# A change to a kernel

A Trainium2 kernel in raw Bass. Each change is traced through the code before it is run; then its result is given, and at the end why.

## The inputs

The reference program's inputs, by name, type and shape:

~~~text
L0_attn_x: float32 [2, 1024, 512]
L0_attn_Wu: float32 [512, 512]
L0_attn_bu: float32 [512]
L0_attn_Wv: float32 [512, 512]
L0_attn_bv: float32 [512]
L0_attn_Wg1: float32 [128, 512]
L0_attn_bg1: float32 [128]
L0_attn_Wg2: float32 [512, 128]
L0_attn_bg2: float32 [512]
L0_attn_conv_w: float32 [512, 1, 3]
L0_attn_conv_b: float32 [512]
L0_ffn_gate_weight: float32 [8, 512]
L0_ffn_wi: float32 [8, 512, 2048]
L0_ffn_wo: float32 [8, 2048, 512]
~~~

## The kernel

This version passes the check below. Parts that the changes do not touch are left out, as marked.

~~~python
from contextlib import ExitStack
import concourse.bass as bass
from concourse import mybir
ALU = mybir.AluOpType
ACT = mybir.ActivationFunctionType
F32 = mybir.dt.float32
F32R = mybir.dt.float32r
BF16 = mybir.dt.bfloat16
I32 = mybir.dt.int32
AX_X = mybir.AxisListType.X
P = 128
BATCH, SEQ, D = 2, 1024, 512
T = BATCH * SEQ
TILES = T // P
DC = D // P
E, INTER = 8, 2048
CAP = 320
SLOTS = E * CAP
# ... lines 19 to 25 stand in the diff
BATCHES = 2
SPLIT = (8, 12)
HALF_B = (12, 14)
VISITED = (2, 6)
MOST = 12
PAIR = 2
PAIRED = TILES // PAIR
RING_T = 8
RING_P = RING_T // PAIR
LT = 4
NW = len(WIDTHS)
# ... lines 37 to 41 left out
PAIRS = INTER // 512
HALF = 256
# ... lines 44 to 49 left out
ICS = HALF // P
# ... lines 51 to 58 left out
def build_kernel(nc, x, wuT, wvT, wg1T, wg2T, small_in, wi, wo, out):
# ... lines 60 to 63 left out
    with ExitStack() as ctx:
        base = (nc.sbuf_base + 31) // 32 * 32
        top = [base]
# ... lines 67 to 73 left out
        def put(name, shape, dt):
            t = at(name, shape, dt, top[0])
            top[0] += size(shape, dt)
            return t
# ... lines 78 to 87 left out
        ones = put("ones", [P, P], BF16)
# ... lines 89 to 92 left out
        fold = put("fold", [P, E], F32)
        mean_w = put("mean_w", [P, P], F32)
        gates = put("gates", [P, DC, STRIP], F32)
        small = put("small", [P, SMALL], F32)
        expo = put("expo", [P, TILES], F32)
        mv = put("mv", [P, TILES, 2], F32)
        var = put("var", [P, TILES], F32)
        neg_mean = put("neg_mean", [P, TILES], F32)
        facts = put("facts", [P, TILES, FACTS], F32)
        rstd, shift = facts[:, :, RSTD], facts[:, :, SHIFT]
# ... lines 103 to 108 stand in the diff
        table = put("table", [P, Q, FACTS], F32)
        away = put("away", [P, Q], F32)
        src = put("src", [P, Q], I32)
        dst = put("dst", [P, Q], I32)
        src_now = put("src_now", [P, 2, CHUNKS], I32)
        dst_now = put("dst_now", [P, 2, CHUNKS], I32)
        facts_now = put("facts_now", [P, 2, CHUNKS, FACTS], F32)
        carry = put("carry", [P, DC], F32)
        stats = put("stats", [P, GROUP, 6], F32)
        row_stats = put("row_stats", [P, TILES, 6], F32)
        one_col = put("one_col", [P, 1], F32)
        shared = top[0]
        raw_wi = [put(f"raw_wi{k}", [P, DC, UNIT], F32) for k in range(2)]
        raw_wo = [put(f"raw_wo{k}", [P, DC, UNIT], F32) for k in range(2)]
        wih = put("wih", [P, 2, DC, HALF], F32R)
        wil = put("wil", [P, 2, DC, HALF], F32R)
        woh = put("woh", [P, 2, ICS, D], F32R)
# ... lines 126 to 133 stand in the diff
        ffn_top = top[0]
        rows = [at(f"rows{k}", [P, CHUNKS, D], F32, a_xt + 20 * KB + k * size([P, CHUNKS, D], F32)) for k in range(2)]
        dn = at("dn", [P, CHUNKS, D], F32, a_xn)
        raw_u = [at(f"raw_u{k}", [P, DC, D], F32, a_xt + 8 * KB * k) for k in range(2)]
        raw_g1 = at("raw_g1", [P, DC, DH], F32, a_xt + 16 * KB)
        raw_g2 = at("raw_g2", [P, D], F32, a_xt + 18 * KB)
        top[0] = shared
        xT = put("xT", [P, DC, SEQ + 2], F32)
        glh = put("glh", [P, 2, DC, GT], F32R)
        a_xTt = top[0]
# ... lines 144 to 166 left out
        acc = [ctx.enter_context(nc.psum_tensor(f"acc{k}", [P, 512], F32)) for k in range(4)]
        psH = [ctx.enter_context(nc.psum_tensor(f"psH{k}", [P, 512], F32)) for k in range(2)]
        psT = [ctx.enter_context(nc.psum_tensor(f"psT{k}", [P, 512], F32)) for k in range(2)]
        ps_logitT = [acc[k][:, 0:PT] for k in (0, 1)]
        ps_logit = [acc[k][:, 0:MOST * E].rearrange("p (t e) -> p t e", e=E) for k in (2, 3)]
        ps_taken = acc[0][:, 0:E]
        ps_rank = [k[:, P:P + MOST * E].rearrange("p (t e) -> p t e", e=E) for k in (acc[2], psH[1])]
        ps_mean = acc[0][:, 0:E]
        ps_table = psH[0][:, 0:Q * FACTS].rearrange("p (f q) -> p q f", q=Q)
        def sem(name):
            return ctx.enter_context(nc.semaphore(name))
        class Layer:
            def __init__(self, n):
# ... lines 180 to 199 left out
                self.dn_done = sem(f"dn_done{n}")
                self.wi_in = [sem(f"wi_in{n}_{k}") for k in range(2)]
                self.wo_in = [sem(f"wo_in{n}_{k}") for k in range(2)]
                self.wi_hi = sem(f"wi_hi{n}")
                self.wi_lo = sem(f"wi_lo{n}")
                self.wo_hi = sem(f"wo_hi{n}")
                self.wo_lo = sem(f"wo_lo{n}")
                self.h_ready = sem(f"h_ready{n}")
                self.gelu_done = sem(f"gelu_done{n}")
                self.ht_hi = sem(f"ht_hi{n}")
# ... lines 210 to 216 stand in the diff
                self.outT_done = sem(f"outT_done{n}")
                self.out_dve = sem(f"out_dve{n}")
                self.kept = sem(f"kept{n}")
                self.res_out = sem(f"res_out{n}")
                self.last_T = sem(f"last_T{n}")
        layers = [Layer(0), Layer(1)]
        x_tile = [sem(f"x_tile{j}") for j in range(GROUP)]
        x_in = [sem(f"x_in{p}") for p in range(GROUP // PAIR, PAIRED)]
        small_loaded = sem("small_loaded")
        w_raw_in = sem("w_raw_in")
# ... lines 227 to 230 left out
        pool_const = sem("pool_const")
        banks_set = sem("banks_set")
# ... lines 233 to 268 left out
        TURNED = (acc[0], acc[1], psH[1], psH[0])
        HELD = [(2, psH[1]), (0, psT[0]), (1, psT[1])]
# ... lines 271 to 284 left out
        def _(sp):
# ... lines 286 to 291 left out
            def load_wi(s, e, u, k):
                sp.dma_start(raw_wi[k][:, :, :],
                             wi[bass.ds(e, 1), :, u * UNIT:(u + 1) * UNIT]
                             .rearrange("a (c p) i -> p (a c) i", p=P)).then_inc(s.wi_in[k], 16)
            def load_wo(s, e, u, k):
                sp.dma_start(raw_wo[k][:, :, :],
                             wo[bass.ds(e, 1), u * UNIT:(u + 1) * UNIT, :]
                             .rearrange("a (c p) d -> p (a c) d", p=P)).then_inc(s.wo_in[k], 16)
            for n, s in enumerate(layers):
# ... lines 301 to 353 left out
        def _(pool):
            pool.memset(ones[:, :], 1.0).then_inc(pool_const, 1)
            pool.memset(ident[:, :], 0.0).then_inc(pool_const, 1)
            pool.memset(tri[:, :], 1.0).then_inc(pool_const, 1)
            pool.memset(mean_w[:, :], 1.0 / D).then_inc(pool_const, 1)
            pool.memset(expo[:, :], -0.5).then_inc(pool_const, 1)
            pool.wait_ge(pool_const, 5)
            pool.affine_select(out=ident[:, :], in_=ident[:, :], compare_op=ALU.not_equal, fill=1.0,
                               base=0, pattern=[[-1, P]], channel_multiplier=1).then_inc(pool_const, 1)
            pool.affine_select(out=tri[:, :], in_=tri[:, :], compare_op=ALU.is_ge, fill=0.0,
                               base=0, pattern=[[1, P]], channel_multiplier=-1).then_inc(pool_const, 1)
            pool.iota(desc[:, :, :], [[0, MOST], [-1, E]], base=E, channel_multiplier=0,
                      allow_small_or_imprecise_dtypes=True).then_inc(pool_const, 1)
            pool.iota(facts[:, :, ROW1], [[P, TILES]], base=1, channel_multiplier=1,
                      allow_small_or_imprecise_dtypes=True).then_inc(pool_const, 1)
            pool.iota(lanes[:, :], [[1, P]], base=1, channel_multiplier=0,
                      allow_small_or_imprecise_dtypes=True).then_inc(pool_const, 1)
            pool.iota(places[:, :], [[1, Q]], base=-Q, channel_multiplier=0,
# ... lines 372 to 379 stand in the diff
                pool.wait_ge(rstd_sem, 2 * g + 1)
                pool.tensor_tensor(shift[:, q], neg_mean[:, q], rstd[:, q], ALU.mult).then_inc(rstd_sem, 1)
            def spread_facts(b, s):
                pool.wait_ge(s.place_done, b + 1)
                q = tiles_of(layers.index(s), b)
                end = HALF_B[layers.index(s)] if b else q.stop
                for t in range(q.start, end, LT):
                    r = slice(t, min(t + LT, end))
                    each = [P, r.stop - r.start, FACTS, Q]
                    pool.tensor_tensor(at_facts[:, r], at_place[:, r, :].unsqueeze(2).to_broadcast(each),
                                       facts[:, r, :].unsqueeze(3).to_broadcast(each),
                                       ALU.mult).then_inc(s.facts_pool, 1)
            def gather(e, a, source, s):
                pool.wait_ge(s.src_set, e + 1)
                if not isinstance(e, int):
                    pool.sem_inc(may_send, 1)
                for k in range(CHUNKS):
                    pool.indirect_dma_start(rows[a][:, k, :], None, source,
                                            bass.IndirectOffsetOnAxis(ap=src_now[:, a, k:k + 1], axis=0)
                                            ).then_inc(gathered[a][k], 16)
            s0 = layers[0]
            for n, s in enumerate(layers):
# ... lines 402 to 422 left out
                def expert(e, a, more, s=s, source=source, target=target):
                    for i, (k, _) in enumerate(HELD):
                        m = ROWS[k]
                        pool.wait_ge(s.out_dve, 3 + 3 * e + i + 1)
                        if not isinstance(e, int):
                            pool.sem_inc(may_send, 1)
                        pool.indirect_dma_start(target[:, :],
                                                bass.IndirectOffsetOnAxis(ap=dst_now[0:m, a, k:k + 1], axis=0),
# ... lines 431 to 433 left out
                        gather(e + 2, a, source, s)
                with pool.Fori(0, E // 2 - 1) as h:
                    for a in range(2):
                        expert(2 * h + a, a, True)
                for a in range(2):
                    expert(E - 2 + a, a, False)
        @block.scalar
        def _(act):
            copy = ACT.Copy
            for j in (1, 3):
# ... lines 444 to 450 stand in the diff
                        ins = act.activation(xn[:, t, :], xt[:, t, :], ACT.Identity,
                                             bias=shift[:, t:t + 1], scale=rstd[:, t:t + 1])
                    ins.then_inc(xn_sem, 1)
                def copy_tiles(p, s=s):
                    if p >= RING_P:
                        act.wait_ge(s.logits_done, p - RING_P + 1)
                    for t in range(PAIR * p, PAIR * p + PAIR):
                        act.wait_ge(s.xT_done, t + 1)
                        act.activation(xTt[:, t % RING_T, :], psT[t % 2][:, :], copy).then_inc(s.xT_copied, 1)
                def copy_logits(p, s=s):
# ... lines 461 to 463 left out
                    act.activation(lgT[:, p % 2, :], ps_logitT[p % 2], copy).then_inc(s.lgT_copied, 1)
# ... lines 465 to 494 left out
                def wi_split(e, step, s=s):
# ... lines 496 to 498 left out
                    act.wait_ge(s.h_ready, ICS * STEPS * e + ICS * (step + 1))
                    act.activation(wih[:, step % 2, :, :],
                                   raw_wi[k][:, :, (step % 2) * HALF:(step % 2 + 1) * HALF],
                                   copy).then_inc(s.wi_hi, 1)
                def wo_split(e, step, s=s):
                    k = (step // 2) % 2
                    if step % 2 == 0:
                        act.wait_ge(s.wo_in[k], 32 * e + 16 * (step // 4 + 1))
                        act.wait_ge(s.mm2a_done, PAIRS * e + step // 2 + 1)
                    else:
                        act.wait_ge(s.acc_done, DC * (PAIRS * e + step // 2 + 1))
                    act.activation(woh[:, step % 2, :, :],
                                   raw_wo[k][:, (step % 2) * ICS:(step % 2 + 1) * ICS, :],
                                   copy).then_inc(s.wo_hi, 1)
                def tokens(e, c, s=s):
                    act.wait_ge(s.tokT_done, DC * e + c + 1)
                    act.activation(dth[:, c, :], TURNED[c][:, 0:CAP], copy).then_inc(s.dt_hi, 1)
                base = 16 * (E // 2) * n
                def norm_rows(e, h, a, k, first=False, s=s, base=base):
                    act.wait_ge(s.now_set, e + 1)
                    act.wait_ge(gathered[a][k], base + 16 * h + 16)
# ... lines 520 to 531 left out
                def gelus(e, step, s=s):
                    act.wait_ge(s.ht_lo, STEPS * e + step + 1)
                    for j in range(ICS):
                        ic = ICS * step + j
                        act.wait_ge(s.h_ready, 2 * ICS + ICS * STEPS * e + ic + 1)
                        act.activation(gel[:, step % 2, j, :], psH[j][:, 0:CAP],
                                       ACT.Gelu).then_inc(s.gelu_done, 1)
                def mixer_weights(i):
                    if i == 0:
                        act.wait_ge(w_raw_in, 64)
                        act.activation(wg1[0][:, :, :], raw_g1[:, :, :], copy).then_inc(g_hi, 1)
                        act.activation(wg2[0][:, :], raw_g2[:, :], copy).then_inc(g_hi, 1)
                    for step in (2 * i, 2 * i + 1):
                        k, c = divmod(step, DC)
                        act.activation((wu, wv)[k][0][:, c, :], raw_u[k][:, c, :], copy).then_inc(uv_hi, 1)
                def expert(h, side, last, s=s):
                    e = 2 * h + side
                    for i in range(PAIRS):
# ... lines 550 to 553 left out
                            wi_split(e, a + 2)
                        gelus(e, b)
                        if not last or b + 2 < STEPS:
                            wi_split(e, b + 2)
                        if not last:
                            for k in ((), (), (0, 1), (2,))[i]:
                                norm_rows(e + 1, h + side, 1 - side, k)
                        if last and s is layers[0]:
                            mixer_weights(i)
                        if not last or a + 2 < STEPS:
# ... lines 564 to 570 stand in the diff
                with act.Fori(0, E // 2 - 1) as h:
                    for a in range(2):
                        expert(h, a, False)
                expert(E // 2 - 1, 0, False)
                expert(E // 2 - 1, 1, True)
                if n == 1:
                    break
                nxt = layers[1]
                def place(g):
                    return 1 + (g % 2) * GT
                def round_xT(g, c):
                    act.activation(xTh[g % 2][:, c, :], xT[:, c, place(g):place(g) + GT], copy).then_inc(n_xTh, 1)
                def take_xT(g):
# ... lines 584 to 589 left out
                    for c in range(DC):
                        act.wait_ge(n_T, DC * g + c + 1)
                        act.activation(xT[:, c, place(g):place(g) + GT], psT[c % 2][:, :], copy).then_inc(n_xT, 1)
# ... lines 593 to 604 left out
                def relu(g):
# ... lines 606 to 608 left out
                    act.activation(hid[:, :], acc[i_h(g) % 4][:, :], ACT.Relu,
                                   bias=small[:, BG10:BG10 + 1]).then_inc(a_h, 1)
                def glob_hi(i):
# ... lines 612 to 615 left out
                    act.activation(glh[:, g % 2, c, :], vg[c % 2][:, :], copy).then_inc(a_glh, 1)
# ... lines 617 to 625 left out
                for g in range(GROUPS):
                    more = g + 1 < GROUPS
                    for c in range(DC):
# ... lines 629 to 632 left out
                        act.activation(gate[:, :], acc[i_gate(g, c) % 4][:, :], ACT.Sigmoid,
# ... lines 634 to 655 left out
        def _(dve):
            seq = [0]
            def then(ins):
                ins.then_inc(dve_seq, 1)
                seq[0] += 1
            def settle():
                dve.wait_ge(dve_seq, seq[0])
            def lo(out, full, hi):
                return dve.tensor_tensor(out, full, hi.bitcast(F32), ALU.subtract)
            def moments(g, var_sem, loaded):
                for j in range(GROUP):
                    if loaded and (j == 0 or loaded[j] is not loaded[j - 1]):
                        dve.wait_ge(loaded[j], 16)
                    then(dve.bn_stats(stats[:, j, :], xt[:, g * GROUP + j, :]))
                spread(g, var_sem)
            def spread(g, var_sem):
                q = slice(g * GROUP, (g + 1) * GROUP)
                settle()
                for j in range(GROUP):
                    then(dve.bn_aggr(mv[:, g * GROUP + j, :], stats[:, j, :]))
                settle()
                then(dve.tensor_scalar(neg_mean[:, q], mv[:, q, 0], -1.0, None, ALU.mult))
                settle()
                dve.tensor_scalar(var[:, q], mv[:, q, 1], EPS, None, ALU.add).then_inc(var_sem, 1)
            def norm_half(rstd_sem, xn0_sem):
                dve.wait_ge(rstd_sem, 1)
                for t in range(GROUP // 2, GROUP):
                    ins = dve.tensor_scalar(xn[:, t, :], xt[:, t, :], mv[:, t, 0:1], rstd[:, t:t + 1],
                                            ALU.subtract, ALU.mult)
                ins.then_inc(xn0_sem, 1)
            def tile_stats(t, loaded=None):
                if loaded:
                    dve.wait_ge(loaded, 16)
                then(dve.bn_stats(row_stats[:, t, :], xt[:, t, :]))
            def batch_moments(b, s):
                q = tiles_of(layers.index(s), b)
                settle()
                for t in range(q.start, q.stop):
                    then(dve.bn_aggr(mv[:, t, :], row_stats[:, t, :]))
                settle()
                then(dve.tensor_scalar(neg_mean[:, q], mv[:, q, 0], -1.0, None, ALU.mult))
                settle()
                dve.tensor_scalar(var[:, q], mv[:, q, 1], EPS, None, ALU.add).then_inc(s.var_done, 1)
            def choose(b, s):
                if b == 0:
                    dve.wait_ge(pool_const, 9)
# ... lines 702 to 706 left out
                then(dve.tensor_reduce(most, logit, AX_X, ALU.max))
                settle()
                then(dve.tensor_tensor(r8[:, q, :], logit, most.unsqueeze(2).to_broadcast(each), ALU.is_equal))
                then(dve.tensor_tensor(sel[:, q], logit, most.unsqueeze(2).to_broadcast(each), ALU.subtract))
                settle()
                then(dve.tensor_tensor(r8[:, q, :], r8[:, q, :], desc[:, 0:m, :], ALU.mult))
                settle()
                then(dve.tensor_reduce(first, r8[:, q, :], AX_X, ALU.max))
                settle()
# ... lines 716 to 718 left out
                dve.tensor_tensor(sel[:, q], sel[:, q], rstd[:, q].unsqueeze(2).to_broadcast(each), ALU.mult
                                  ).then_inc(s.diff_done, 1)
            def place(b, s):
# ... lines 722 to 725 left out
                dve.tensor_tensor(r8[:, q, :], ps_rank[b][:, 0:m, :], ohb[:, q], ALU.mult).then_inc(s.rank_used, 1)
                dve.wait_ge(s.exp_done, b + 1)
                then(dve.tensor_reduce(t8[:, 6, q], sel[:, q], AX_X, ALU.add))
                dve.wait_ge(s.rank_used, b + 1)
                then(dve.tensor_reduce(t8[:, 2, q], r8[:, q, :], AX_X, ALU.add))
                settle()
                then(dve.tensor_scalar(t8[:, 3, q], t8[:, 2, q], P + 0.5, None, ALU.is_gt))
                then(dve.reciprocal(t8[:, 7, q], t8[:, 6, q]))
                settle()
                then(dve.scalar_tensor_tensor(t8[:, 4, q], t8[:, 2, q], 2 * P + 0.5, t8[:, 3, q], ALU.is_gt, ALU.add))
                then(dve.tensor_scalar(facts[:, q, WEIGHT], t8[:, 7, q], 0.5, None, ALU.mult))
                settle()
                then(dve.scalar_tensor_tensor(t8[:, 5, q], t8[:, 4, q], -float(P), t8[:, 2, q], ALU.mult, ALU.add))
                then(dve.scalar_tensor_tensor(t8[:, 8, q], t8[:, 1, q], -float(CHUNKS), t8[:, 4, q], ALU.mult, ALU.add))
                settle()
                if b == 0:
                    dve.wait_ge(pool_const, 12)
# ... lines 743 to 751 left out
            def spread_facts(s):
                dve.wait_ge(s.place_done, BATCHES)
                r = slice(HALF_B[layers.index(s)], TILES)
                each = [P, r.stop - r.start, FACTS, Q]
                dve.tensor_tensor(at_facts[:, r], at_place[:, r, :].unsqueeze(2).to_broadcast(each),
                                  facts[:, r, :].unsqueeze(3).to_broadcast(each), ALU.mult).then_inc(s.facts_dve, 1)
            def pack_counts(s):
                if s is layers[0]:
                    dve.wait_ge(pool_const, 13)
                dve.wait_ge(s.rank_done, BATCHES + 1)
                then(dve.tensor_tensor(over_w[:, :, :], ps_taken.unsqueeze(2).to_broadcast([P, E, NW - 1]),
# ... lines 763 to 768 stand in the diff
                then(dve.tensor_reduce(code1[:, :], code8[:, :], AX_X, ALU.add))
                settle()
                dve.tensor_copy(code[:, :], code1[:, :]).then_inc(s.taken_done, 1)
            def tables(s):
                dve.wait_ge(s.tabled, 1)
                dve.tensor_scalar(src_now[:, 0, :], ps_table[:, 0:CHUNKS, ROW1], -1.0, 0.0, ALU.add, ALU.max
                                  ).then_inc(s.src_set, 1)
                dve.tensor_scalar(src_now[:, 1, :], ps_table[:, CHUNKS:2 * CHUNKS, ROW1], -1.0, 0.0, ALU.add, ALU.max
                                  ).then_inc(s.src_set, 1)
                then(dve.tensor_copy(table[:, :, :], ps_table))
                settle()
                dve.tensor_copy(facts_now[:, 0], table[:, 0:CHUNKS, :]).then_inc(s.now_set, 1)
                pack_counts(s)
                then(dve.tensor_scalar(src[:, :], table[:, :, ROW1], -1.0, 0.0, ALU.add, ALU.max))
                then(dve.scalar_tensor_tensor(away[:, :], table[:, :, ROW1], 1.0, trash[:, :], ALU.subtract, ALU.subtract))
                settle()
                then(dve.scalar_tensor_tensor(away[:, :], table[:, :, ROW1], 0.5, away[:, :], ALU.is_gt, ALU.mult))
                settle()
# ... lines 787 to 794 stand in the diff
            then(dve.memset(gates[:, :, :], 0.0))
            for e in range(E):
                then(dve.memset(digit[:, e:e + 1], float(2 ** (CODE * e))))
            dve.wait_ge(small_loaded, 16)
            settle()
            dve.wait_ge(gates_summed, 1)
            dve.tensor_tensor(gates[:, :, 0:E], small[:, GATE0:BU0].rearrange("p (c e) -> p c e", c=DC),
                              ps_mean.unsqueeze(1).to_broadcast([P, DC, E]), ALU.subtract).then_inc(gates_set, 1)
            then(dve.memset(one_col[:, :], 1.0))
# ... lines 804 to 809 stand in the diff
                                      AX_X, ALU.add).then_inc(fold_set, 1)
                    for t in range(TILES):
                        tile_stats(t, x_tile[t] if t < GROUP else x_in[(t - GROUP) // PAIR])
                        if t == SPLIT[0] - 1:
                            batch_moments(0, s)
                    choose(0, s)
                    batch_moments(1, s)
                    place(0, s)
                    lane(0, s)
                    choose(1, s)
# ... lines 820 to 834 left out
                def wo_split(e, step, s=s):
                    k = (step // 2) % 2
                    dve.wait_ge(s.wo_hi, STEPS * e + step + 1)
                    lo(wol[:, step % 2, :, :], raw_wo[k][:, (step % 2) * ICS:(step % 2 + 1) * ICS, :],
                       woh[:, step % 2, :, :]).then_inc(s.wo_lo, 1)
                def tokens(e, c, s=s):
                    dve.wait_ge(s.dt_hi, DC * e + c + 1)
                    lo(dtl[:, c, :], TURNED[c][:, 0:CAP], dth[:, c, :]).then_inc(s.dt_lo, 1)
                base = 16 * (E // 2) * n
                def stage(e, h, a, sources, s=s, base=base):
                    for k in range(CHUNKS):
# ... lines 846 to 851 stand in the diff
                                        ).then_inc(s.src_set, 1)
                wi_split(0, 0)
                tables(s)
                wi_split(0, 1)
                for c in range(DC):
                    tokens(0, c)
                wo_split(0, 0)
                def hidden_split(e, step, s=s):
                    k = step % 2
                    dve.wait_ge(s.gelu_done, ICS + ICS * (STEPS * e + step + 1))
                    if k == 0:
                        dve.wait_ge(s.mm2a_done, PAIRS * e + step // 2 + 1)
                    else:
                        dve.wait_ge(s.acc_done, DC * (PAIRS * e + step // 2 + 1))
                    dve.tensor_copy(hth[:, k, :, :], gel[:, k, :, :]).then_inc(s.ht_hi, 1)
                    dve.wait_ge(s.ht_hi, STEPS * e + step + 1)
                    lo(htl[:, k, :, :], gel[:, k, :, :], hth[:, k, :, :]).then_inc(s.ht_lo, 1)
# ... lines 869 to 878 left out
                def expert(h, side, last, sources, s=s):
                    e = 2 * h + side
                    for i in range(PAIRS):
                        a, b = 2 * i, 2 * i + 1
                        wo_split(e, b)
                        hidden_split(e, a)
                        if not last or a + 2 < STEPS:
                            wi_split(e, a + 2)
                        hidden_split(e, b)
                        if not last or b + 2 < STEPS:
                            wi_split(e, b + 2)
                        if i == 2 and not last:
                            stage(e, h, side, sources)
                        if last and s is layers[0]:
# ... lines 893 to 898 stand in the diff
                    dve.wait_ge(s.now_set, e + 1)
                    for i, (k, bank) in enumerate(HELD):
                        m = ROWS[k]
                        if last:
                            dve.wait_ge(s.last_T, i + 1)
                        else:
                            dve.wait_ge(s.outT_done, e + 2)
                        out_rows = rows[side][0:m, k, :]
                        dve.scalar_tensor_tensor(out_rows, bank[0:m, :], facts_now[0:m, side, k, WEIGHT:WEIGHT + 1],
                                                 out_rows, ALU.mult, ALU.add).then_inc(s.out_dve, 1)
# ... lines 909 to 939 left out
                def adds(w):
                    dve.wait_ge(p_conv, w + 1)
                    dve.tensor_tensor(xt[:, w, :], psT[w % 2][:, :], xt[:, w, :], ALU.add).then_inc(d_addc, 1)
                    dve.wait_ge(p_uv, w + 1)
                    dve.wait_ge(d_addc, w + 1)
                    dve.tensor_tensor(xt[:, w, :], psH[w % 2][:, :], xt[:, w, :], ALU.add).then_inc(d_addu, 1)
                def chain(g, c):
# ... lines 947 to 951 left out
                    dve.scalar_tensor_tensor(ug[:, :], acc[i_u(g, c) % 4][:, :], small[:, BU0 + c:BU0 + c + 1],
                                             gate[:, :], ALU.add, ALU.mult).then_inc(d_ug, 1)
# ... lines 954 to 957 left out
                    then(dve.tensor_tensor_scan(ug[:, :], one_col[:, :].to_broadcast([P, GT]), ug[:, :],
                                                start, ALU.mult, ALU.add))
# ... lines 960 to 964 left out
                    dve.scalar_tensor_tensor(vg[c % 2][:, :], acc[i_v(g, c) % 4][:, :],
                                             small[:, BV0 + c:BV0 + c + 1],
                                             gate[:, :], ALU.add, ALU.mult).then_inc(d_vg, 1)
                    settle()
                    dve.wait_ge(d_vg, i + 1)
                    if g % 2 == 0:
                        then(dve.tensor_copy(carry[:, c:c + 1], ug[:, GT - 1:GT]))
                    dve.tensor_tensor(vg[c % 2][:, :], vg[c % 2][:, :], ug[:, :], ALU.mult).then_inc(d_glob, 1)
                def tap(g, k):
# ... lines 974 to 978 left out
                    for c in range(DC):
                        dve.wait_ge(d_tap if k else a_conv, DC * g + c + 1)
                        dve.scalar_tensor_tensor(
                            convT(g, c), xT[:, c, q:q + GT],
                            small[:, CW0 + 3 * c + k:CW0 + 3 * c + k + 1], convT(g, c),
                            ALU.mult, ALU.add).then_inc(d_conv if k else d_tap, 1)
# ... lines 985 to 1023 left out
                adds(held + 2)
                next_stats(held + 2)
                adds(held + 3)
                next_stats(held + 3)
                batch_moments(1, nxt)
                lane(2, nxt)
        @block.tensor
        def _(pe):
            def product(out, lhs, rhs, first, last):
                (lh, ll), (rh, rl) = lhs, rhs
# ... lines 1034 to 1044 stand in the diff
                if k >= 2:
                    pe.wait_ge(*turned[k - 2])
                turned.append((freed_by, value))
                return psT[k % 2]
            codes = pe.alloc_register("codes")
            width = pe.alloc_register("width")
            visits = [[], []]
            marks = []
            pe.wait_ge(pool_const, 1)
            def warm(times):
                for _ in range(times):
                    pe.matmul(psT[1][:, :], ones[:, :], ones[:, :].unsqueeze(1).to_broadcast([P, DC, P]),
                              start=True, stop=True)
            warm(WARM)
            pe.wait_ge(pool_const, 8)
            def gate_means():
                pe.wait_ge(small_loaded, 16)
                for c in range(DC):
                    ins = pe.matmul(ps_mean, mean_w[:, :], small[:, GATE0 + c * E:GATE0 + (c + 1) * E],
                                    start=(c == 0), stop=(c == DC - 1))
                ins.then_inc(gates_summed, 1)
            for n, s in enumerate(layers):
                pe.sem_inc(s.h_ready, 2 * ICS)
                pe.sem_inc(s.mm2a_done, 1)
                pe.sem_inc(s.acc_done, DC)
                def turn(p, s=s):
                    for t in range(PAIR * p, PAIR * p + PAIR):
                        if s is layers[1]:
                            pe.wait_ge(d_addu, t + 1)
                        elif t < GROUP:
                            pe.wait_ge(x_tile[t], 16)
                        else:
                            pe.wait_ge(x_in[p - GROUP // PAIR], 16)
                        to = turn_bank(s.xT_copied, t + 1)
                        for c in range(DC):
                            ins = pe.transpose(to[:, c * P:(c + 1) * P], xt[:, t, c * P:(c + 1) * P], ident[:, :])
                        ins.then_inc(s.xT_done, 1)
                def logits(p, s=s):
                    pe.wait_ge(s.xT_copied, PAIR * p + PAIR)
                    if p == 0:
                        if s is layers[0]:
                            pe.wait_ge(gates_set, 1)
                            pe.wait_ge(banks_set, 1)
                        else:
                            pe.wait_ge(d_vg, DC * GROUPS)
                    if p >= 2:
                        pe.wait_ge(s.lgT_copied, p - 1)
                    first = PAIR * p % RING_T
                    for c in range(DC):
                        strip = slice(c * STRIP, (c + 1) * STRIP)
                        ins = pe.matmul(ps_logitT[p % 2][strip, :], gates[:, c, :],
                                        xTt[:, first:first + PAIR, c * P:(c + 1) * P],
                                        start=True, stop=True, tile_position=(0, c * STRIP))
                    ins.then_inc(s.logits_done, 1)
                def folds(p, s=s, n=n):
                    pe.wait_ge(s.lgT_copied, p + 1)
# ... lines 1101 to 1108 left out
                def ranks(b, s=s, n=n):
# ... lines 1110 to 1114 left out
                    for k in range(1, m):
                        ins = pe.matmul(to[:, k:, :], ones[:, :], ohb[:, q.start:q.stop - k, :],
                                        start=False, stop=(k == m - 1))
                    ins.then_inc(s.rank_done, 1)
                def earlier(s=s, n=n):
# ... lines 1120 to 1122 left out
                    for t in range(SPLIT[n]):
                        pe.matmul(ps_rank[1][:, 0:m, :], ones[:, :], ohb[:, t, :].unsqueeze(1).to_broadcast([P, m, E]),
                                  start=(t == 0), stop=False)
                    for t in range(SPLIT[n]):
                        pe.matmul(ps_taken, ones[:, :], ohb[:, t, :], start=(t == 0), stop=False)
                def take_counts(s=s, n=n):
                    for t in range(SPLIT[n], TILES):
                        ins = pe.matmul(ps_taken, ones[:, :], ohb[:, t, :], start=False, stop=(t == TILES - 1))
                    ins.then_inc(s.rank_done, 1)
                def tabulate(first, end, s=s, n=n):
                    for t in range(first, end):
# ... lines 1134 to 1139 left out
                        ins = pe.matmul(psH[0][:, 0:Q * FACTS], at_lane[:, t, :],
# ... lines 1141 to 1144 left out
                def peek(n=n):
                    done = visits[n]
                    if done:
                        w = WIDTHS[len(done) - 1]
# ... lines 1149 to 1175 left out
                tabulate(LT * n, SPLIT[n])
                if n == 0:
                    warm(WARM_LANES)
                tabulate(SPLIT[n], TILES)
                for _ in range(3):
                    peek()
                def turn_tokens(e, c, s=s):
                    for k in range(CHUNKS):
                        q = k * P
                        ins = pe.transpose(TURNED[c][:, q:q + P], dn[:, k, c * P:(c + 1) * P], ident[:, :])
# ... lines 1186 to 1192 stand in the diff
                        pe.wait_ge(s.gelu_done, ICS * (STEPS * e + step) + j + 1)
                        if k == 0 and j == 0:
                            pe.wait_ge(s.dt_lo, DC * e + DC)
                        if k == 0 and j == 1:
                            pe.wait_ge(s.out_dve, 3 * e + 1)
                        for c in range(DC):
                            i = slice(j * P, (j + 1) * P)
                            ins = product(psH[j][:, 0:w], (wih[:, k, c, i], wil[:, k, c, i]),
                                          (dth[:, c, 0:w], dtl[:, c, 0:w]), c == 0, c == DC - 1)
                        ins.then_inc(s.h_ready, 1)
                def mm2(e, step, k, w, s=s):
                    pe.wait_ge(s.wo_lo, STEPS * e + step + 1)
                    pe.wait_ge(s.ht_lo, 2 + STEPS * e + step + 1)
# ... lines 1206 to 1213 stand in the diff
                        ins.then_inc(s.mm2a_done, 1)
# ... lines 1215 to 1221 stand in the diff
                def turn_rest(s=s):
                    k, bank = HELD[0]
                    q, m = k * P, ROWS[k]
                    for c in range(DC):
                        ins = pe.transpose(bank[0:m, c * P:(c + 1) * P], eoT[:, c, q:q + m], ident[:, :])
                    ins.then_inc(s.outT_done, 1)
# ... lines 1228 to 1234 stand in the diff
                            if c == DC - 1:
                                ins.then_inc(s.last_T, 1)
                def expert(e, w, s=s):
                    pe.wait_ge(s.dt_lo, DC * e + 3)
                    clear_acc()
                    turn_rest()
                    with pe.Fori(0, PAIRS) as i:
                        mm1(e, 2 * i, 0, w)
                        mm1(e, 2 * i + 1, 1, w)
                        mm2(e, 2 * i, 0, w)
                        mm2(e, 2 * i + 1, 1, w)
                def dispatch(what, n=n):
                    last = len(WIDTHS) - 1
                    pe.br(f"{what}_test_0_{n}")
                    for k, w in enumerate(WIDTHS):
                        with nc.body(f"{what}_test_{k}_{n}", valid_engines=[pe.engine]):
                            if k < last:
                                pe.br_lt(width, k + 1, on_true=f"{what}_{w}_{n}", on_false=f"{what}_test_{k + 1}_{n}")
                            else:
                                pe.br(f"{what}_{w}_{n}")
                pe.wait_ge(s.taken_done, 1)
                pe.reg_load(codes, code[0:1, 0:1])
                pe.wait_ge(s.wi_lo, 1)
                pe.addr_align(BLOCK, offset=BLOCK - 2, max_nops=0)
                with pe.Fori(0, E) as e:
# ... lines 1260 to 1266 stand in the diff
                    pe.reg_alu(codes, codes, CODE, ALU.logical_shift_right)
                    head = nc.cur_bb
                    dispatch("run")
                    nc.switch_bb(f"join_{n}", parent=head)
                turn_last()
                pe.addr_align(BLOCK, offset=BLOCK - 1, max_nops=0)
                pe.br(f"done_{n}")
                over_bb = nc.cur_bb
                for k, w in enumerate(WIDTHS):
# ... lines 1276 to 1287 left out
                def bank(freed_by, value):
# ... lines 1289 to 1292 left out
                    return acc[u % 4][:, :]
# ... lines 1294 to 1312 left out
                def times_wu(g, j):
# ... lines 1314 to 1320 left out
                    for c in range(DC):
                        ins = product(psH[j % 2][:, :], (glh[:, a, c, q], gll[:, a, c, q]),
                                      (wu[0][:, c, :], wu[1][:, c, :]), c == 0, c == DC - 1)
                    ins.then_inc(p_uv, 1)
                def hidden(g):
                    a = g % 2
                    to = bank(a_h, g + 1)
# ... lines 1328 to 1332 left out
                def projection(g, w, c, freed_by):
                    a = g % 2
                    to = bank(freed_by, DC * g + c + 1)
# ... lines 1336 to 1347 left out
                for g in range(GROUPS):
                    more = g + 1 < GROUPS
                    for c in range(DC):
# ... lines 1351 to 1354 left out
                        to = bank(a_gate, DC * g + c + 1)
# ... lines 1356 to 1435 left out
~~~

## The check

Each version is built for the chip and then run in the instruction-level simulator with its race detector on. The run must end, and the outputs must be finite and agree with the reference within bounds. A version can fail by a data race, a semaphore race, a deadlock, NaN or inf, wrong values, a read of memory that it has not written, or a refusal by the build. The simulator fills memory that was never written with NaN and refuses most reads of bytes that still belong to an earlier tile.

## Change 1, to the kernel above

~~~diff
--- before.py
+++ after.py
@@ -19,7 +19,8 @@
 CHUNKS = 3
 ROWS = [128, 128, 64]
 Q = E * CHUNKS
-WIDTHS = range(240, CAP + 1, 16)
+WIDTHS = (192, 256, 272, 288, 304, 320)
+JOINT = 256
 GROUP = 4
 GROUPS = TILES // GROUP
 GT = GROUP * P
@@ -103,6 +104,9 @@
         over_w = put("over_w", [P, E, NW - 1], F32)
         least = put("least", [P, E, NW - 1], F32)
         digit = put("digit", [P, E], F32)
+        joint = put("joint", [P, E], F32)
+        joint_now = put("joint_now", [P, 2], F32)
+        nil = put("nil", [P, 2], BF16)
         code8 = put("code8", [P, E], F32)
         code1 = put("code1", [P, 1], F32)
         code = put("code", [P, 1], I32)
@@ -126,8 +130,8 @@
         wol = put("wol", [P, 2, ICS, D], F32R)
         a_gel = top[0]
         gel = put("gel", [P, 2, ICS, CAP], F32)
-        hth = put("hth", [P, 2, ICS, CAP], F32R)
-        htl = put("htl", [P, 2, ICS, CAP], F32R)
+        ht = put("ht", [P, 2, ICS, 2, CAP], F32R)
+        hth, htl = ht[:, :, :, 0, :], ht[:, :, :, 1, :]
         dth = put("dth", [P, DC, CAP], F32R)
         dtl = put("dtl", [P, DC, CAP], F32R)
         eoT = put("eoT", [P, DC, CAP], F32)
@@ -210,7 +214,8 @@
                 self.ht_lo = sem(f"ht_lo{n}")
                 self.mm2a_done = sem(f"mm2a_done{n}")
                 self.acc_done = sem(f"acc_done{n}")
-                self.eoT_done = sem(f"eoT_done{n}")
+                self.eoT_sum = sem(f"eoT_sum{n}")
+                self.eoT_copied = sem(f"eoT_copied{n}")
                 self.tokT_done = sem(f"tokT_done{n}")
                 self.dt_hi = sem(f"dt_hi{n}")
                 self.dt_lo = sem(f"dt_lo{n}")
@@ -372,8 +377,9 @@
                       allow_small_or_imprecise_dtypes=True).then_inc(pool_const, 1)
             pool.iota(trash[:, :].rearrange("p (e k) -> p e k", e=E), [[CAP, E], [P, CHUNKS]], base=T,
                       channel_multiplier=1, allow_small_or_imprecise_dtypes=True).then_inc(pool_const, 1)
-            pool.iota(least[:, :, :], [[0, E], [WIDTHS.step, NW - 1]], base=WIDTHS.start, channel_multiplier=0,
-                      allow_small_or_imprecise_dtypes=True).then_inc(pool_const, 1)
+            for k, w in enumerate(WIDTHS[:-1]):
+                ins = pool.memset(least[:, :, k:k + 1], float(w))
+            ins.then_inc(pool_const, 1)
             def power(g, q, var_sem, rstd_sem):
                 pool.wait_ge(var_sem, g + 1)
                 pool.tensor_tensor(rstd[:, q], var[:, q], expo[:, q], ALU.pow).then_inc(rstd_sem, 1)
@@ -444,7 +450,6 @@
                 act.dma_start(xt[:, j, :], x_tiles[:, j, :]).then_inc(x_tile[j], 16)
             for n, s in enumerate(layers):
                 act.sem_inc(s.gelu_done, ICS)
-                act.sem_inc(s.eoT_done, DC)
                 def norm(g, rstd_sem, xn_sem, tiles=GROUP):
                     act.wait_ge(rstd_sem, 2 * (g + 1))
                     for t in range(g * GROUP, g * GROUP + tiles):
@@ -564,7 +569,7 @@
                             wo_split(e, a + 2)
                     for c in range(DC):
                         act.wait_ge(s.acc_done, DC * (PAIRS * e + PAIRS) + c + 1)
-                        act.activation(eoT[:, c, :], acc[c][:, 0:CAP], copy).then_inc(s.eoT_done, 1)
+                        act.activation(eoT[:, c, :], acc[c][:, 0:CAP], copy).then_inc(s.eoT_copied, 1)
                     if not last:
                         for c in range(DC):
                             tokens(e + 1, c)
@@ -763,6 +768,7 @@
                                        least[:, :, :], ALU.is_gt))
                 settle()
                 then(dve.tensor_reduce(code8[:, :], over_w[:, :, :], AX_X, ALU.add))
+                then(dve.tensor_scalar(joint[:, :], ps_taken, JOINT + 0.5, None, ALU.is_lt))
                 settle()
                 then(dve.tensor_tensor(code8[:, :], code8[:, :], digit[:, :], ALU.mult))
                 settle()
@@ -787,8 +793,14 @@
                 then(dve.tensor_tensor(dst[:, :], away[:, :], trash[:, :], ALU.add))
                 settle()
                 then(dve.tensor_copy(dst_now[:, 0, :], dst[:, 0:CHUNKS]))
-                settle()
-            for bank in (*acc[2:], *psH):
+                then(dve.tensor_copy(joint_now[:, 0:1], joint[:, 0:1]))
+                settle()
+            dve.memset(nil[:, :], 0.0)
+            for bank in acc[:2]:
+                dve.memset(bank[:, JOINT:], 0.0)
+            for bank in acc[2:]:
+                dve.memset(bank[:, :], 0.0)
+            for bank in psH:
                 ins = dve.memset(bank[:, 0:CAP], 0.0)
             ins.then_inc(banks_set, 1)
             then(dve.memset(eoT[:, :, :], 0.0))
@@ -804,6 +816,7 @@
             for n, s in enumerate(layers):
                 dve.sem_inc(s.ht_lo, 2)
                 dve.sem_inc(s.out_dve, 3)
+                dve.sem_inc(s.eoT_sum, DC)
                 if n == 0:
                     dve.wait_ge(pool_const, 8)
                     dve.tensor_reduce(fold[:, :], ident[:, :].rearrange("p (c r) -> p r c", r=STRIP)[:, 0:E, :],
@@ -846,6 +859,7 @@
                         dve.wait_ge(gathered[1 - a][k], base + 16 * h + 16 * a + 16)
                     q = bass.ds(CHUNKS * e + CHUNKS, CHUNKS)
                     dve.tensor_copy(dst_now[:, 1 - a, :], dst[:, q])
+                    dve.tensor_copy(joint_now[:, 1 - a:2 - a], joint[:, bass.ds(e + 1, 1)])
                     dve.tensor_copy(facts_now[:, 1 - a], table[:, q, :]).then_inc(s.now_set, 1)
                     if sources:
                         dve.tensor_copy(src_now[:, a, :], src[:, bass.ds(CHUNKS * e + 2 * CHUNKS, CHUNKS)]
@@ -893,6 +907,11 @@
                             mixer_weights(i)
                         if not last or a + 2 < STEPS:
                             wo_split(e, a + 2)
+                    for c in range(DC):
+                        dve.wait_ge(s.acc_done, DC * (PAIRS * e + PAIRS) + c + 1)
+                        dve.wait_ge(s.eoT_copied, DC * e + c + 1)
+                        dve.scalar_tensor_tensor(eoT[:, c, 0:JOINT], acc[c][:, JOINT:], joint_now[:, side:side + 1],
+                                                 eoT[:, c, 0:JOINT], ALU.mult, ALU.add).then_inc(s.eoT_sum, 1)
                     if not last:
                         for c in range(DC):
                             tokens(e + 1, c)
@@ -1034,11 +1053,15 @@
                 pe.matmul(out, lh, rh, start=first, stop=False)
                 pe.matmul(out, lh, rl, start=False, stop=False)
                 return pe.matmul(out, ll, rh, start=False, stop=last)
-            def onto(out, lhs, rhs):
-                (lh, ll), (rh, rl) = lhs, rhs
-                pe.matmul(out, lh, rh, start=False, stop=False, skip_group_check=True)
-                pe.matmul(out, lh, rl, start=False, stop=False, skip_group_check=True)
-                return pe.matmul(out, ll, rh, start=False, stop=False, skip_group_check=True)
+            def onto(bank, w, lhs, both):
+                lh, ll = lhs
+                if w <= JOINT:
+                    pe.matmul(bank.rearrange("p (r q) -> p r q", r=2)[:, :, 0:w], lh, both[:, :, 0:w],
+                              start=False, stop=False, skip_group_check=True)
+                else:
+                    for r in range(2):
+                        pe.matmul(bank[:, 0:w], lh, both[:, r, 0:w], start=False, stop=False, skip_group_check=True)
+                return pe.matmul(bank[:, 0:w], ll, both[:, 0, 0:w], start=False, stop=False, skip_group_check=True)
             turned = []
             def turn_bank(freed_by, value):
                 k = len(turned)
@@ -1186,7 +1209,7 @@
                     ins.then_inc(s.tokT_done, 1)
                 def clear_acc():
                     for c in range(DC):
-                        pe.matmul(acc[c][:, 510:512], ones[:, :], ones[:, 0:2], start=True, stop=True)
+                        pe.matmul(acc[c][:, 510:512], ones[:, :], nil[:, :], start=True, stop=True)
                 def mm1(e, step, k, w, s=s):
                     pe.wait_ge(s.wi_lo, STEPS * e + step + 1)
                     for j in range(ICS):
@@ -1206,8 +1229,7 @@
                     for c in range(DC):
                         for j in range(ICS):
                             d = slice(c * P, (c + 1) * P)
-                            ins = onto(acc[c][:, 0:w], (woh[:, k, j, d], wol[:, k, j, d]),
-                                       (hth[:, k, j, 0:w], htl[:, k, j, 0:w]))
+                            ins = onto(acc[c][:, :], w, (woh[:, k, j, d], wol[:, k, j, d]), ht[:, k, j])
                         if k == 1:
                             ins.then_inc(s.acc_done, 1)
                     if k == 0:
@@ -1215,7 +1237,7 @@
                 def turn_out(e, s=s):
                     pe.wait_ge(s.out_dve, 3 * e)
                     for c in range(DC):
-                        pe.wait_ge(s.eoT_done, DC * e + c + 1)
+                        pe.wait_ge(s.eoT_sum, DC * e + c + 1)
                         for k, bank in HELD[1:]:
                             q, m = k * P, ROWS[k]
                             pe.transpose(bank[0:m, c * P:(c + 1) * P], eoT[:, c, q:q + m], ident[:, :])
@@ -1228,7 +1250,7 @@
                 def turn_last(s=s):
                     pe.wait_ge(s.out_dve, 3 * E)
                     for c in range(DC):
-                        pe.wait_ge(s.eoT_done, DC * E + c + 1)
+                        pe.wait_ge(s.eoT_sum, DC * E + c + 1)
                         for k, bank in HELD:
                             q, m = k * P, ROWS[k]
                             ins = pe.transpose(bank[0:m, c * P:(c + 1) * P], eoT[:, c, q:q + m], ident[:, :])
@@ -1260,7 +1282,7 @@
                     pe.wait_ge(s.dn_done, CHUNKS * e + CHUNKS)
                     for c in range(DC):
                         if c < 2:
-                            pe.wait_ge(s.eoT_done, DC * e + c + 1)
+                            pe.wait_ge(s.eoT_sum, DC * e + c + 1)
                         turn_tokens(e, c)
                     turn_out(e)
                     pe.reg_alu(width, codes, 2 ** CODE - 1, ALU.bitwise_and)
~~~

### Trace

1. The diff, in order.
 - `WIDTHS` becomes the six-entry tuple (192, 256, 272, 288, 304, 320), and `JOINT = 256` is new.
 - SBUF gains `joint` [P,8] F32, `joint_now` [P,2] F32 and `nil` [P,2] BF16.
 - `hth` and `htl` become views of one `ht` [P,2,ICS,2,CAP].
 - Semaphore `eoT_done` splits into `eoT_sum` (DVE) and `eoT_copied` (ACT).
 - Pool fills `least` by memsets instead of an iota.
 - ACT's credit of DC on `eoT_done` goes. Its copies increment `eoT_copied`.
 - `pack_counts` writes `joint` from `ps_taken`.
 - `tables` and `stage` fill `joint_now`.
 - DVE memsets `nil`, `acc[0..1]` columns 256:512, `acc[2..3]` whole and `psH` 0:320.
 - DVE credits `eoT_sum` with 4, and adds `acc[c][:, 256:]` times `joint_now` onto `eoT`.
 - `onto` takes the whole bank and both halves of `ht`. `clear_acc` uses `nil`.
 - PE waits name `eoT_sum`.

2. Widths and codes. `NW` was len(range(240,321,16)) = 6 and is 6 now, so `over_w` and `least` keep their shapes. With thresholds 192, 256, 272, 288, 304, a count of 192 gives code 0, 256 gives 1, 257 gives 2 and 320 gives 5. `dispatch` reaches six bodies. `joint` is count < 256.5, true exactly for codes 0 and 1, whose w is 192 or 256. `w <= JOINT` in `onto` picks the same set, so flag and body agree on every count.

3. `least` on Pool. k = 0..4 writes `least[:, :, k:k+1]`; only the last memset increments `pool_const`. The count runs 5 memsets, 2 selects, then desc 8, facts 9, lanes 10, places 11, trash 12, least 13. `dve.wait_ge(pool_const, 13)` is met. Could an earlier memset be unfinished? The Trainium skill's GPSIMD page says each core starts an instruction after finishing its share of the previous one, and that an instruction completes when all eight cores are done. The last completion therefore covers the other four.

4. Space and layout. `ht` holds 2·ICS·2·320 floats, the sum of the old two. New bytes are 32 + 8 + 4 before padding, a small growth, and the total cannot be formed here. `ht[:, :, :, 0, :]` is [P,2,ICS,CAP], so `hth[:, k, :, :]` still matches `gel[:, k, :, :]`.

5. `onto`, w = 256. The output view is [P,2,256], 512 columns and one bank. Moving is `ht[:, k, j][:, :, 0:256]`, also [P,2,256]. Columns 0:256 receive lh·rh, columns 256:512 receive lh·rl, then ll·rh adds onto 0:256. With w = 192 the columns are 0:192 and 256:448. With w = 272 both r passes and ll·rh land on 0:272, as the old code did. The 512-column limit of the skill's PSUM page is met exactly.

6. Accumulation bits. `clear_acc` issues a start=True matmul on columns 510:512, which clears the bits of the bank and sets those two. At w = 256 the first `onto` reaches 510:512 and adds there. What does it add to? ones·nil = 0, so nothing is lost. The old `ones[:, 0:2]` would have left 128 there, which `nil` avoids. Every other column is overwritten first. `nil` is written by DVE before the memset that increments `banks_set`, and PE passes `pe.wait_ge(banks_set, 1)` in `logits(0)`, long before `clear_acc`.

7. The DVE read of `acc[c][:, 256:512]` happens for non-joint experts too, multiplied by 0, so NaN there would survive. For c = 2, 3 the full memset covers it. For c = 0, 1 the memset covers 256:512. ACT's read of 0:320 in those banks finds 0:256 written by `logits` (four strips over 128 partitions, PT columns) and by `turn_tokens`, which writes up to column 384. For w = 192, columns 192:256 and 448:512 are finite leftovers. Columns 256:320 of `eoT` then hold low-part products, but slots past the count are unfilled, and their `dst` comes from `trash`. Finite and harmless.

8. Semaphore values, expert 0. `acc_done` starts at 4. The last odd step raises it from 16 to 17..20, and DVE waits 16+c+1 = 17..20. `eoT_copied` goes 1..4 against `DC * e + c + 1` = 1..4. `eoT_sum` starts at 4; PE at e = 0 waits for 1..4 and passes, and at e = 1 waits for 5..8, raised by expert 0's adds. Expert 7: copies reach 32, sums reach 36, and `turn_last` waits for 33..36. Each of the two semaphores has one incrementing engine.

9. Could the new DVE wait close a cycle? At the end of expert e, DVE needs PE to finish e. All `wo_split`, `wi_split` and `hidden_split` of e precede the block, so PE lacks nothing. ACT's copy needs only `acc_done`. PE's `turn_tokens(e+1)` needs `eoT_sum`, then ACT and DVE `tokens` follow. The chain has one direction.

10. Bank use of the add. DVE touches `acc[c]` only after ACT's copy c is done, when ACT is on another bank. PE's next writers are `turn_tokens` into `acc[0..1]`, after `if c < 2: pe.wait_ge(s.eoT_sum, ...)`, and `clear_acc` on all four, after `turn_out` has waited for all four sums. ACT's next write to `eoT` follows PE's next `acc_done`, hence also those sums.

11. `joint_now` read. The block stands before `dve.wait_ge(s.now_set, e + 1)`. The skill's VectorE page warns that same-engine read-after-write needs a semaphore. Is there one? ACT's `norm_rows(e)` waits `now_set` ≥ e+1, and that increment follows the `joint_now` copy in DVE's FIFO. ACT later increments `eoT_copied`, which DVE awaits. For e = 0 the copy uses `then` and a `settle()` follows. Column `1 - a` is the next expert's side, and index e+1 peaks at 7.

12. `joint` reads `ps_taken` in `acc[0]` before `taken_done`. PE waits `taken_done` before `turn_tokens` can overwrite that bank. Its writer is settled before the `joint_now` copy.

13. The startup memset of `acc[0][:, 256:]`. `gate_means` writes `acc[0][:, 0:8]` from PE after `pool_const` 8 and `small_loaded`; no printed wait orders it after the DVE memset. Its call site is left out. The bytes are disjoint, so no value can be lost by overlap of addresses. The PSUM page makes simultaneous use of one bank a collision even on disjoint columns. Do they coincide? The memsets stand before DVE's `small_loaded` wait, `nil` and `acc[0]` first among them, about 256 cycles or 0.3 µs. PE must first run `warm(WARM)`, see eight Pool instructions finish, and have a DMA of about 2 µs land. They stay far apart in time, but this is ordering by timing, and a detector demanding a proven order per bank would object.

14. Operand legality. The add has one tensor input in PSUM, one in SBUF and an SBUF scalar. The `joint` op has one PSUM input. The `nil` matmul is bf16 on both sides.

15. Weighing. Arithmetic, bits, counts and reuse all close. The riskiest new access is the DVE read of `acc[c][:, JOINT:]`, closed by `dve.wait_ge(s.eoT_copied, DC * e + c + 1)` and by PE's `eoT_sum` waits. The remaining doubt is step 13's bank sharing at startup, with disjoint bytes and a wide time gap. The forecast is a pass, with a race as the alternative.

Verdict before the run: it passes the check (chance of passing: 71 in 100).

### Result

The version failed with a data race.

~~~text
PsumBankConflict: PSUM bank conflict (core 0): PE WRITE(acc0) and the earlier DVE WRITE(acc0) both use PSUM bank 0, partitions 0-31, and nothing orders them: the earlier instruction is DVE instruction #2 and engine PE is only synchronized with DVE instructions through #0.
Prior Instruction I-2338 : DVE Memset out=[dt.float32@acc0_set+256:[[512, 128], [1, 256]]] mode=Const constant=0 
Current Instruction I-4504 :  PE Matmult wait:S[small_loaded]>=16 out=[dt.float32@acc0_set:[[512, 128], [1, 8]]] in=[dt.float32@small_69_set:[[64, 128], [1, 8]], dt.float32@mean_w_67_set:[[128, 128], [1, 128]]] start_tensor_calc=True stop_tensor_calc=False tile_size=(128, 128) tile_position=(0, 0) 
~~~

## Trying a fix

Step 13 found it: I-2338, DVE instruction #2, is the new memset of `acc[0][:, JOINT:]`, and I-4504 is the first matmul in `gate_means`, which waits only for `small_loaded`. PE is synchronized through DVE #0. `gate_means` must wait for `banks_set` too.

~~~diff
--- before.py
+++ after.py
@@ -1082,4 +1082,5 @@
             pe.wait_ge(pool_const, 8)
             def gate_means():
+                pe.wait_ge(banks_set, 1)
                 pe.wait_ge(small_loaded, 16)
                 for c in range(DC):
~~~

`banks_set` rises with the last bank memset, which follows the one of `acc[0]` in DVE's queue, so PE's matmul comes after both. DVE waits for `gates_summed` only later, so no cycle is visible. No count or byte of space changes. `acc[1]` is first written by PE in `logits`, behind the same semaphore. The remaining risk is a fault further on that this early stop hid, such as in the reads of `joint_now` or in the values. Chance of passing: 82 in 100.

The patched version passed the check.

The run confirms that the added `banks_set` wait orders the two writes; the patched version was not run on a chip. It cures the fault and keeps all of the change. It holds `gate_means` for the `acc[1]`, `acc[2]`, `acc[3]` and `psH` memsets too, a little more order than `acc[0]` needs. The later `pe.wait_ge(banks_set, 1)` in `logits` is now redundant.

## Why change 1 failed

The rule is the one on the Trainium skill's PSUM page: two engines on one bank and quadrant need an order, even on disjoint columns. The kernel before the change, which passes, memset only `(*acc[2:], *psH)`, so `acc[0]` had no such write, and the first `banks_set` wait could stay in `logits`, behind `gates_set`.

On a chip, simultaneous accesses would collide and could drop the DVE write. Whether these two ever coincide there is not run.

The trace in hindsight. Step 13 found the exact pair, stated the missing order and the disjoint-column rule, then closed it with "They stay far apart in time". It had itself written that a detector demanding a proven order would object. The check runs with its race detector on, so elapsed time orders nothing: between two engines only a chain of semaphores does. Step 15 then reduced an unordered pair to "remaining doubt" and forecast a pass.

The printed code was enough to expect the missing order. The chain `gates_summed`, `gates_set`, then `pe.wait_ge(banks_set, 1)` shows that this matmul had to precede the first printed wait on the memsets. The call site was not needed for that. A wait in a left-out line before the call could still have given the order; the message shows that none did. The patched version puts the wait where that chain points, inside `gate_means`.

The counts in steps 3 and 8 hold: `least` is the thirteenth increment, and the last four increments of expert 0 raise `acc_done` from 16 to 20.

To carry over. When a change adds an access to a PSUM bank, be it an initializing write or a read, list every other engine's accesses to the same quadrants of that bank, aliases such as `ps_mean` included, and find a semaphore chain for each. Disjoint columns and a long expected gap are not an order.
